# A change to a kernel

A Trainium2 kernel in raw Bass. Each change is traced through the code before it is run; then its result is given, and at the end why.

## The inputs

From the reference program:

~~~python
kernel_name = 'mk_adaln_ffn_d2_seqx_r4_3f4676'
~~~

The reference program's inputs, by name, type and shape:

~~~text
x: float32 [2, 1024, 256]
fside_16xSxS_0: float32 [16, 1024, 1024]
cond_64: float32 [2, 64]
mask_BxS_bk0: bool [2, 1024]
L0_cond_g_in: float32 [256]
L0_cond_null_attn_bias: float32 [16]
L0_cond_Wq: float32 [256, 1024]
L0_cond_Wkv: float32 [256, 128]
L0_cond_Wo: float32 [1024, 256]
L0_cond_g_out: float32 [256]
L0_ffn_weight: float32 [256, 256]
L1_cond_wt: float32 [8, 256]
L1_cond_wg: float32 [8, 64]
L1_cond_w_gate: float32 [8, 256, 128]
L1_cond_w_up: float32 [8, 256, 128]
L1_cond_w_down: float32 [8, 128, 256]
L1_cond_sw_gate: float32 [256, 256]
L1_cond_sw_up: float32 [256, 256]
L1_cond_sw_down: float32 [256, 256]
L1_ffn_ln1_weight: float32 [256]
L1_ffn_ln1_bias: float32 [256]
L1_ffn_ln2_weight: float32 [256]
L1_ffn_ln2_bias: float32 [256]
L1_ffn_qkv_weight: float32 [384, 256]
L1_ffn_proj_weight: float32 [256, 256]
L1_ffn_router_weight: float32 [8, 256]
L1_ffn_moe_w1: float32 [8, 256, 512]
L1_ffn_moe_w2: float32 [8, 512, 256]
~~~

## The kernel

This version passes the check below. Parts that the changes do not touch are left out, as marked.

~~~python
import concourse.bass as bass
from concourse import mybir
from contextlib import ExitStack
F32 = mybir.dt.float32
F32R = mybir.dt.float32r
BF16 = mybir.dt.bfloat16
U8 = mybir.dt.uint8
I32 = mybir.dt.int32
ALU = mybir.AluOpType
ACT = mybir.ActivationFunctionType
AX = mybir.AxisListType
P = 128
B, S, D = 2, 1024, 256
# ... lines 14 to 75 left out
        self.before = sbuf(st, "rt_before", [P, P], BF16)
# ... lines 77 to 92 left out
        self.earlier = sbuf(st, "rt_earlier", [1, E, E])
# ... lines 94 to 190 left out
def feed_forward_stage(nc, sbuf, psum, sem, aps, keep, ahead, routing, routed_rows, scattered):
# ... lines 192 to 195 left out
    with ExitStack() as st:
# ... lines 197 to 239 left out
        chosen_ready, counted, placed, rows_free, padding_ready, stored = (
            sem(f"ff_{n}") for n in ("chosen_ready", "counted", "placed", "rows_free", "padding_ready", "stored"))
# ... lines 242 to 247 left out
        with nc.Block() as block:
# ... lines 249 to 258 left out
            def _(pool):
                pool.memset(ones[:], 1.0).then_inc(ones_set, 1)
                pool.sem_inc(rows_free, 1)
                for it in range(B):
# ... lines 263 to 265 left out
                    if it:
# ... lines 267 to 269 left out
                        pool.sem_inc(rows_free, 1)
            @block.vector
            def _(dve):
# ... lines 273 to 300 left out
                with dve.Fori(0, B) as it:
# ... lines 302 to 340 left out
                    dve.wait_ge(rows_free, it + 1)
# ... lines 342 to 560 left out
def pair_attention_stage(nc, sbuf, psum, sem, aps, keep, routing, routed_rows, mixed, out):
# ... lines 562 to 564 left out
    with ExitStack() as st:
# ... lines 566 to 593 left out
        names = ("loaded step var_ready rstd_ready xh_ready turned lT_ready qkv_ready qkv_read prod_ready first_ready scores_ready "
                 "exp_ready attn_ready attnT_ready proj_ready ha_ready summed logits_ready logits_read gate_exp_ready "
                 "chosen_ready counted placed rows_free table_step table_ready stored mixed_in tiles_in").split()
        (loaded, step, var_ready, rstd_ready, xh_ready, turned, lT_ready, qkv_ready, qkv_read, prod_ready, first_ready, scores_ready,
         exp_ready, attn_ready, attnT_ready, proj_ready, ha_ready, summed, logits_ready, logits_read,
         gate_exp_ready, chosen_ready, counted, placed, rows_free, table_step, table_ready, stored, mixed_in, tiles_in) = (sem("pa_" + n) for n in names)
# ... lines 600 to 617 left out
        with nc.Block() as block:
# ... lines 619 to 649 left out
            def _(pool):
                pool.sem_inc(summed, 1)
                pool.sem_inc(rows_free, 1)
                def scatter(it):
# ... lines 654 to 656 left out
                    pool.sem_inc(rows_free, 1)
                def body(it, first):
                    for norm in range(2):
                        for r in range(2):
                            pool.wait_ge(var_ready, 4 * it + 2 * norm + r + 1)
                            pool.tensor_tensor(rstd[r][:], rstd[r][:], power4, ALU.pow).then_inc(rstd_ready, 1)
                        if norm == 0 and not first:
                            scatter(it - 1)
                    for r in range(2):
                        pool.wait_ge(ha_ready, 2 * it + r + 1)
                        pool.tensor_tensor(group_tiles(xs, it, r), group_tiles(xs, it, r),
                                           ha[r][:].rearrange("p (b i) d -> p b i d", b=B), ALU.add).then_inc(summed, 1)
                body(0, True)
                with pool.Fori(1, POS) as it:
                    body(it, False)
                pool.wait_ge(placed, POS)
                scatter_rows(pool, rt, range(EARLY), routed_rows, scattered)
            @block.vector
            def _(dve):
                yacc_f = flat(yacc)
                dve.tensor_copy(rt.carry[:], rt.slabs[:])
                with dve.Fori(0, POS) as it:
                    steps = Steps(PER_BODY)
                    dve.wait_ge(gate_exp_ready, it + 1)
                    dve.wait_ge(summed, 2 * it + 1)
                    dve.wait_ge(tiles_in, it + 1)
                    def moments(source, r):
                        for j in range(4):
                            last = dve.bn_stats(stats[r][:, j, :], source(j))
                        last.then_inc(step, steps.up())
                        dve.wait_ge(step, steps.here(it))
                        apart(dve, marks)
                        for j in range(4):
                            last = dve.bn_aggr(mv[r][:, j, :], stats[r][:, j, :])
                        last.then_inc(step, steps.up())
                        dve.wait_ge(step, steps.here(it))
                        dve.tensor_scalar(rstd[r][:], mv[r][:, :, 1], EPS, None, ALU.add).then_inc(var_ready, 1)
                    def normalise(source, r, norm, out):
                        dve.wait_ge(rstd_ready, 4 * it + 2 * norm + r + 1)
                        for j in range(4):
                            last = dve.tensor_scalar(out[r][:, j, 0:D], source(j), mv[r][:, j, 0:1], rstd[r][:, j:j + 1],
                                                     ALU.subtract, ALU.mult)
                        last.then_inc(xh_ready, 1)
                    for r in range(2):
                        moments(lambda j: yacc_f[:, tile(it, r, j)], r)
                    for r in range(2):
                        normalise(lambda j: yacc_f[:, tile(it, r, j)], r, 0, xh)
                    for r in range(2):
                        if r:
                            dve.wait_ge(attn_ready, 2 * it + r)
                        dve.wait_ge(qkv_read, 2 * it + r + 1)
                        for i in range(2):
                            for b in range(B):
                                last = dve.tensor_tensor(prod[:, i, b].rearrange("p (k r) d -> p k r d", k=KV),
                                                         by_kv(qkv(r, 1, i, 0)), heads(qkv(r, b, i, 1)), ALU.mult)
                        last.then_inc(step, steps.up())
                        dve.wait_ge(step, steps.here(it))
                        dve.tensor_reduce(score[r][:], prod[:], AX.X, ALU.add).then_inc(step, steps.up())
                        dve.wait_ge(step, steps.here(it))
                        dve.tensor_tensor(peak[r][:], score[r][:, :, 0, :], score[r][:, :, 1, :], ALU.max).then_inc(step, steps.up())
                        dve.wait_ge(step, steps.here(it))
                        dve.tensor_tensor(score[r][:], score[r][:], peak[r][:].unsqueeze(2).broadcast_to([P, 2, 2, H]),
                                          ALU.subtract).then_inc(scores_ready, 1)
                        dve.wait_ge(exp_ready, 2 * it + r + 1)
                        dve.tensor_tensor(peak[r][:], score[r][:, :, 0, :], score[r][:, :, 1, :], ALU.add).then_inc(step, steps.up())
                        dve.wait_ge(step, steps.here(it))
                        dve.reciprocal(peak[r][:], peak[r][:]).then_inc(step, steps.up())
                        dve.wait_ge(step, steps.here(it))
                        dve.tensor_tensor(score[r][:], score[r][:], peak[r][:].unsqueeze(2).broadcast_to([P, 2, 2, H]),
                                          ALU.mult).then_inc(step, steps.up())
                        dve.wait_ge(step, steps.here(it))
                        for i in range(2):
                            for b in range(B):
                                last = dve.tensor_tensor(prod[:, i, b].rearrange("p (k r) d -> p k r d", k=KV),
                                                         heads(qkv(r, b, i, 2)), per_head(score[r][:, i, b]), ALU.mult)
                        last.then_inc(prod_ready, 1)
                        dve.wait_ge(prod_ready, 2 * it + r + 1)
                        dve.tensor_tensor(attn[r][:, 2:4, :], prod[:, :, 0].rearrange("p i h d -> p i (h d)"),
                                          prod[:, :, 1].rearrange("p i h d -> p i (h d)"), ALU.add).then_inc(attn_ready, 1)
                    for r in range(2):
                        dve.wait_ge(proj_ready, 2 * it + r + 1)
                        dve.tensor_tensor(ha[r][:].rearrange("p (b i) d -> p b i d", b=B),
                                          p_ps[:].rearrange("p (b i) d -> p b i d", b=B),
# ... lines 740 to 747 stand in the diff
                                        rt.ids[:].rearrange("p (b i) -> p b i", b=B)[:, :, bass.ds(4 * it + 2 * r, 2)])
                    dve.wait_ge(logits_ready, 2 * it + 2)
                    dve.tensor_reduce(row[:].rearrange("p (r j) -> p r j", r=2), both_logits, AX.X, ALU.max).then_inc(step, steps.up())
                    dve.wait_ge(step, steps.here(it))
                    dve.tensor_tensor(by_group(gate), both_logits,
                                      row[:].rearrange("p (r j) -> p r j", r=2).unsqueeze(3).broadcast_to([P, 2, GROUP, E]),
                                      ALU.subtract).then_inc(logits_read, 1)
                    dve.wait_ge(gate_exp_ready, it + 2)
                    dve.tensor_reduce(row[:], gate[:], AX.X, ALU.add).then_inc(step, steps.up())
                    dve.wait_ge(step, steps.here(it))
                    dve.reciprocal(row[:], row[:]).then_inc(step, steps.up())
                    dve.wait_ge(step, steps.here(it))
                    dve.tensor_tensor(gate[:], gate[:], row[:].unsqueeze(2).broadcast_to([P, PAIR, E]),
                                      ALU.mult).then_inc(step, steps.up())
                    dve.wait_ge(step, steps.here(it))
                    gate_top_two(dve, step, steps, it, gate[:], (above[:], more[:], rt.ties[:], rt.rank[:]), rt.rows[:, :, D:D + E])
                    dve.tensor_scalar(rt.chosen[:], rt.rank[:], 1.5, None, ALU.is_lt).then_inc(chosen_ready, 1)
                    dve.wait_ge(counted, it + 1)
                    place_rows(dve, step, steps, it, rt, counts, totals).then_inc(placed, 1)
                    dve.wait_ge(placed, it + 1)
                    assert steps.n == PER_BODY, steps.n
                make_table(dve, rt, table_step, table_ready)
            @block.scalar
            def _(act):
                act.wait_ge(loaded, LOADS)
                act.sem_inc(gate_exp_ready, 1)
                with act.Fori(0, POS) as it:
                    def evacuate(r, norm, out, n):
                        for c in range(DC):
                            act.wait_ge(turned, 6 * DC * it + n + DC * r + c + 1)
                            if norm is None:
                                act.activation(out[r][:, c, :], x_ps[c][:], ACT.Copy).then_inc(attnT_ready, 1)
                            else:
                                act.activation(out[r][:, c, :], x_ps[c][:], ACT.Identity, scale=ln_w[norm][:, c:c + 1],
                                               bias=ln_b[norm][:, c:c + 1]).then_inc(lT_ready, 1)
                    for r in range(2):
                        evacuate(r, 0, lT, 0)
                    for r in range(2):
                        act.wait_ge(qkv_ready, 2 * it + r + 1)
                        for j in range(4):
                            last = act.activation(qkv_sb[r][:, j, :], q_ps[j][:, 0:QKV], ACT.Copy)
                        last.then_inc(qkv_read, 1)
                        act.wait_ge(qkv_read, 2 * it + r + 1)
                        for i in range(2):
                            last = act.activation(by_kv(attn[r][:, i, :]), heads(qkv(r, 0, i, 2)), ACT.Copy)
                        last.then_inc(first_ready, 1)
                        if r:
                            evacuate(0, None, attnT, 2 * DC)
                        act.wait_ge(scores_ready, 2 * it + r + 1)
                        act.activation(score[r][:], score[r][:], ACT.Exp, scale=HD ** -0.5).then_inc(exp_ready, 1)
                    evacuate(1, None, attnT, 2 * DC)
                    for r in range(2):
                        act.wait_ge(qkv_ready, 2 * it + 2)
                        evacuate(r, 1, lT, 4 * DC)
                    act.wait_ge(logits_read, it + 1)
                    act.activation(gate[:], gate[:], ACT.Exp).then_inc(gate_exp_ready, 1)
            @block.tensor
            def _(pe):
                pe.wait_ge(loaded, LOADS)
                with pe.Fori(0, POS) as it:
                    def turn(source, r, read):
                        for c in range(DC):
                            if read(c):
                                pe.wait_ge(*read(c))
                            for j in range(4):
                                last = pe.transpose(x_ps[c][:, P * j:P * j + P], source[r][:, j, P * c:P * c + P], ident)
                            last.then_inc(turned, 1)
                    for r in range(2):
                        pe.wait_ge(xh_ready, 4 * it + r + 1)
                        turn(xh, r, lambda c: (lT_ready, 4 * DC * it + c + 1) if r else None)
                    for r in range(2):
                        if r:
                            pe.wait_ge(qkv_read, 2 * it + r)
                        pe.wait_ge(lT_ready, 4 * DC * it + DC * (r + 1))
                        for j in range(4):
                            for c in range(DC):
                                last = pe.matmul(q_ps[j][:, 0:QKV], lT[r][:, c, P * j:P * j + P], w_qkv[:, c, :],
                                                 start=(c == 0), stop=(c == DC - 1))
                        last.then_inc(qkv_ready, 1)
                    for r in range(2):
                        pe.wait_ge(first_ready, 2 * it + r + 1)
                        pe.wait_ge(attn_ready, 2 * it + r + 1)
                        turn(attn, r, lambda c: (attnT_ready, 2 * DC * it + DC * (r - 1) + c + 1) if r else
                             (lT_ready, 4 * DC * it + DC + c + 1))
                        if r:
                            pe.wait_ge(ha_ready, 2 * it + r)
                        pe.wait_ge(attnT_ready, 2 * DC * it + DC * (r + 1))
                        for j in range(4):
                            for c in range(DC):
                                last = pe.matmul(p_ps[:, j, :], attnT[r][:, c, P * j:P * j + P], w_proj[:, c, :],
                                                 start=(c == 0), stop=(c == DC - 1))
                        last.then_inc(proj_ready, 1)
                    for r in range(2):
# ... lines 841 to 847 stand in the diff
                                last = pe.matmul(logits[r][:, j, :], lT[r][:, c, P * j:P * j + P],
                                                 w_router[:, c, :], start=(c == 0), stop=(c == DC - 1))
                        last.then_inc(logits_ready, 1)
                    pe.wait_ge(chosen_ready, it + 1)
                    count_chosen(pe, rt, counts, totals).then_inc(counted, 1)
def routed_mixture_stage(nc, sbuf, psum, sem, name, keep, ln, routing, routed_rows, target, late):
    ident, w_hi, w_lo, w_in, rows, rows_in, y, scattered = keep
    rt = routing
    HIDDEN, UP = (F2, F2) if ln else (M1, 2 * M1)
    FC = HIDDEN // P
    W1 = DC * UP
    HALF = BUFS // 2
    FULL = ROUTED // BUFS
    with ExitStack() as st:
        x = [sbuf(st, f"{name}x{i}", [P, DC, P]) for i in range(2)]
        x_hi = [sbuf(st, f"{name}x_hi{i}", [P, DC, P], F32R) for i in range(2)]
        x_lo = [sbuf(st, f"{name}x_lo{i}", [P, DC, P], F32R) for i in range(2)]
        h = [sbuf(st, f"{name}h{i}", [P, HIDDEN]) for i in range(2)]
        h_hi = [sbuf(st, f"{name}h_hi{i}", [P, FC, P], F32R) for i in range(2)]
        h_lo = [sbuf(st, f"{name}h_lo{i}", [P, FC, P], F32R) for i in range(2)]
        x_ps = psum(st, name + "x_ps", [P, DC, P])
        u_ps = [psum(st, f"{name}u_ps{i}", [P, CW]) for i in range(2)]
        h_ps = [psum(st, f"{name}h_ps{i}", [P, CW]) for i in range(2)]
        o_ps = [psum(st, f"{name}o_ps{i}", [P, CW]) for i in range(2)]
        marks, padded, loaded, w_hi_ready, w_lo_ready = (sem(name + n) for n in ("marks", "padded", "loaded", "w_hi_ready", "w_lo_ready"))
        x_turned, x_ready, x_hi_ready, x_lo_ready, up_ready, slope_ready, leaky_ready, h_ready, h_turned, h_hi_ready, h_lo_ready = (
            sem(name + n) for n in ("x_turned", "x_ready", "x_hi_ready", "x_lo_ready", "up_ready", "slope_ready", "leaky_ready",
                                    "h_ready", "h_turned", "h_hi_ready", "h_lo_ready"))
        down_ready, scaled = sem(name + "down_ready"), sem(name + "scaled")
        added = [sem(f"{name}added{i}") for i in range(2)]
        if ln:
            ln_w = sbuf(st, name + "ln_w", [P, DC])
            ln_b = sbuf(st, name + "ln_b", [P, DC])
        else:
            slope = [sbuf(st, f"{name}slope{i}", [P, M1]) for i in range(2)]
            leaky = [sbuf(st, f"{name}leaky{i}", [P, M1]) for i in range(2)]
        def bodies(eng, body):
            body(0)
            with eng.Fori(1, FULL) as g:
                body(g)
            body(FULL)
        def exists(g, k):
            return not isinstance(g, int) or BUFS * g + k < ROUTED
        def load(table, engine, g, n, most):
            if isinstance(g, int):
                n = min(n, ROUTED - BUFS * g)
            return nc.values_load_multi_w_load_instructions(table[0:1, bass.ds(BUFS * g, n)], engines=[engine],
                                                            min_val=0, max_val=most)[1]
        with nc.Block() as block:
            @block.sync
            def _(sp):
                if ln:
                    sp.dma_start(ln_w[:], ln[0]).then_inc(loaded, 16)
                    sp.dma_start(ln_b[:], ln[1]).then_inc(loaded, 16)
                if late:
                    store_padding(sp, rt, routed_rows, padded)
                    sp.wait_ge(padded, 16 * E)
                    sp.wait_ge(scattered, 16 * NT * TOP)
                def body(g):
                    at = load(rt.row_of, mybir.EngineType.SP, g, BUFS, E * SLAB + P * (SPARES - 1))
                    for k in range(BUFS):
                        if not exists(g, k):
                            continue
                        wait(sp, added[k % 2], 16 * (HALF * (g - 1) + k // 2 + 1))
                        sp.dma_start(rows[k], routed_rows[bass.ds(at[k], P), :]).then_inc(rows_in[k], 16)
                if late:
                    load_first_rows(sp, nc, rt, routed_rows, rows, rows_in)
                with sp.Fori(1, FULL) as g:
                    body(g)
                body(FULL)
            @block.gpsimd
            def _(pool):
                if late:
                    scatter_rows(pool, rt, range(EARLY, PAIR), routed_rows, scattered)
                def body(g):
                    clear = load(rt.clear_at, mybir.EngineType.Pool, g, BUFS, 16 * ROUTED)
                    for k in range(BUFS):
                        if not exists(g, k):
                            continue
                        wait(pool, added[k % 2], 16 * (HALF * g + k // 2))
# ... lines 928 to 1859 left out
~~~

## The check

Each version is built for the chip and then run in the instruction-level simulator with its race detector on. The run must end, and the outputs must be finite and agree with the reference within bounds. A version can fail by a data race, a semaphore race, a deadlock, NaN or inf, wrong values, a read of memory that it has not written, or a refusal by the build. The simulator fills memory that was never written with NaN and refuses most reads of bytes that still belong to an earlier tile. The race detector takes semaphore waits and drains, with what follows from them, as order. Queue order serves between TensorE's matmuls and transposes, except in the row-tile case below; on another engine it does not order a compute instruction's write after an earlier compute instruction's read, whatever the distance. It also counts as data races, when nothing orders them, two engines on one PSUM bank and 32-partition quadrant, reads included; two matmuls from different row tiles of one tiling mode into one bank and quadrant; and two Pool instructions in which different Q7 cores both read or both write the same 16 partitions, the cores being counted from each operand's start partition. A wait on an engine's compute instruction covers its earlier compute instructions. Most reads of SBUF or PSUM bytes last written under another tensor's name are refused, padding included.

## Change 1, to the kernel above

~~~diff
--- before.py
+++ after.py
@@ -740,8 +740,8 @@
                                           group_tiles(yacc, it, r), ALU.add).then_inc(ha_ready, 1)
                         dve.wait_ge(ha_ready, 2 * it + r + 1)
                         moments(lambda j: ha[r][:, j, :], r)
-                    dve.wait_ge(rows_free, it + 1)
-                    for r in range(2):
+                        if r == 0:
+                            dve.wait_ge(rows_free, it + 1)
                         normalise(lambda j: ha[r][:, j, :], r, 1, srow)
                     for r in range(2):
                         dve.tensor_copy(srow[r][:, :, D + E].bitcast(I32).rearrange("p (b i) -> p b i", b=B),
@@ -841,7 +841,8 @@
                         pe.wait_ge(xh_ready, 4 * it + 2 + r + 1)
                         turn(srow, r, lambda c: (lT_ready, 4 * DC * it + 2 * DC + c + 1) if r else
                              (attnT_ready, 2 * DC * it + DC + c + 1))
-                    for r in range(2):
+                        if r == 0:
+                            pe.wait_ge(ha_ready, 2 * it + 2)
                         pe.wait_ge(lT_ready, 4 * DC * it + 2 * DC + DC * (r + 1))
                         for j in range(4):
                             for c in range(DC):
~~~

### Trace

1. The diff, hunk by hunk.
 - DVE hunk: `dve.wait_ge(rows_free, it + 1)` moves inside the `for r` loop under `if r == 0`, and `normalise(..., r, 1, srow)` joins that loop. Touches `ha`, `mv`, `rstd`, `srow`, `rstd_ready`, `xh_ready`, `rows_free`.
 - PE hunk: the router matmuls join the `turn(srow, r, ...)` loop, with `pe.wait_ge(ha_ready, 2 * it + 2)` at r = 0. Touches `x_ps`, `lT`, `logits`, `lT_ready`, `logits_ready`.

2. DVE counts. At it = 0, r = 0, `moments` raises `var_ready` to 3, then `normalise` waits `rstd_ready` >= 3. Pool's norm = 1, r = 0 trip waits `var_ready` >= 3 and raises `rstd_ready` to 3, needing nothing from r = 1. At r = 1 the numbers are 4 and 4. At it = 5 they are 23 and 24. The last trip follows the same formula. `normalise` never calls `steps.up()`, so the step order and the `PER_BODY` assert keep their values.

3. Can the earlier `rows_free` wait stall? Pool starts it at 1 and `scatter(it - 1)` adds one before Pool's norm = 1 trips. The wait for it + 1 therefore needs the scatter of the previous trip's rows, which were placed before this trip began, and Pool's norm = 0 trips ahead of it, whose `var_ready` DVE has already raised. Pool reaches norm = 1 afterwards and serves `rstd_ready`. No cycle forms.

4. Does `srow[0]` get overwritten too early? Old readers are the scatter, covered by `rows_free`, and PE's `turn(srow, 0)` of the previous trip. That turn precedes the previous `logits_ready`, on which DVE waited at 2*(it-1) + 2. The write also now precedes `proj_ready` 2*it + 2, so `attn[1]` and `attnT[1]` may still be live; they are separate names in the printed lines, and their allocations are left out.

5. `mv`, `rstd`, `stats` and `ha` are indexed by r. `normalise` at r = 0 reads the index-0 set; the next work writes the index-1 set. `mv[0]` is covered by the `step` wait, `rstd[0]` by Pool's increment, `ha[0]` by `ha_ready`. The next trip's writes to index 0 come after `logits_ready`, which follows `xh_ready`, so the read-before-write order stands.

6. PE waits at it = 0. r = 0: `xh_ready` 3, `turn(srow, 0)` with `attnT_ready` DC + c + 1, then `ha_ready` 2, `lT_ready` 3*DC, four j of matmuls, `logits_ready` 1. r = 1: `xh_ready` 4, `turn(srow, 1)` with `lT_ready` 2*DC + c + 1, then 4*DC, `logits_ready` 2. ACT's `turned` thresholds run 4*DC + c + 1 and 5*DC + c + 1, and PE still raises `turned` in that order.

7. Could `ha_ready` >= 2 deadlock PE? DVE's second add needs `proj_ready` 2, already issued by PE above this loop, and before that `rstd_ready` 3 and `rows_free` 1 from Pool. None of these needs a router matmul or `logits_ready`. At it = 5 the wait is for 12, the second add of that trip. Closed by PE's own earlier `proj_ready`.

8. Which bank do the logits use? The allocation is left out. If they share `p_ps`, the old second `xh_ready` implied that DVE had finished both adds; the new first `xh_ready` (4*it + 3) implies only the add of r = 0. The Trainium skill on PSUM counts a PE write against a DVE read in one bank and quadrant as a collision, so this would bite, but `ha_ready` 2*it + 2 orders both reads first.

9. If they share `q_ps`, ACT's reads precede `lT_ready` 3*DC on its queue, and DVE's q/k/v operands come from the ACT copy `qkv_sb`. Could they share `x_ps`, where `turn(srow, 1)` would now overwrite `logits[0]`? The earlier order let `logits[0]` start at `lT_ready` 3*DC while ACT could still read the second turn from `x_ps`, which would itself collide; the passing kernel excludes it.

10. Does interleaving disturb accumulation? Each j group starts and stops before the next. The PSUM page of the Trainium skill says a first matmul clears bits and leaves data, so `logits[0]` survives the start flags of `logits[1]`. The turns go to `x_ps`.

11. Before ACT writes `lT[1]`, it has waited for `qkv_ready` 2*it + 2, so the old readers of `lT[1]` are finished. DVE reads `both_logits` only after `logits_ready` 2*it + 2.

12. Weighing: counts agree, no cycle appears, and no operand is new. The riskiest access is the earlier `logits[0]` write against the second `p_ps` read, closed by `pe.wait_ge(ha_ready, 2 * it + 2)`. The residue is the unprinted allocations. The forecast is a pass.

Verdict before the run: it passes the check (chance of passing: 88 in 100).

### Result

The version passed the check.

## Why change 1 passed

A near version failed with a data race:

~~~text
PsumBankConflict: PSUM bank conflict (core 0): PE WRITE(pa_p_ps) and the earlier DVE READ(pa_p_ps) both use PSUM bank 6, partitions 0-31, and nothing orders them: the earlier instruction is DVE instruction #2135 and engine PE is only synchronized with DVE instructions through #2134.
Prior Instruction I-11073 : DVE TensorTensor wait:S[pa_proj_ready]>=R[DVE_tmp_11009] out=[dt.float32@pa_ha1_set:[[1024, 128], [1, 1024]]] in=[dt.float32@pa_p_ps_set:[[1024, 128], [1, 1024]], dt.float32@yacc_set:R[DVE_tmp_10921][[4096, 128], [2048, 2], [1, 512]]] op=AluOpType.add  update:S[pa_ha_ready]++1
[cut]
~~~

From that version to this one:

~~~diff
--- before.py
+++ after.py
@@ -842,4 +842,6 @@
                         turn(srow, r, lambda c: (lT_ready, 4 * DC * it + 2 * DC + c + 1) if r else
                              (attnT_ready, 2 * DC * it + DC + c + 1))
+                        if r == 0:
+                            pe.wait_ge(ha_ready, 2 * it + 2)
                         pe.wait_ge(lT_ready, 4 * DC * it + 2 * DC + DC * (r + 1))
                         for j in range(4):
~~~

The place that could break is the first router matmul. Merging PE's loops puts the `logits[0]` matmuls before the `xh_ready` wait of r = 1. In the old code that second wait, `4 * it + 2 + r + 1` with r = 1, came after DVE's second `moments`, so both adds that read `p_ps` were finished before any router matmul. After the merge the first `xh_ready` covers only the add of r = 0, because `normalise` for r = 0 now runs before DVE's second add.

The line that restores the order is `pe.wait_ge(ha_ready, 2 * it + 2)`: the second add itself raises `ha_ready` to that value.

The near version lacks only this wait. Its message names a PE write and DVE's `TensorTensor` reading `pa_p_ps` into `pa_ha1_set`, the r = 1 add, both in bank 6, partitions 0-31, with PE synchronized one DVE instruction short. The PE write carries the name `pa_p_ps`, so the logits likely are a view of that tensor; the allocation is not printed.

The rule, from the check and the PSUM skill page, is that two engines on one bank and quadrant need an order, reads included. The wait cannot deadlock: the second add needs `proj_ready` at `2 * it + 2`, which PE issues before this loop, and before that `rstd_ready` and `rows_free` from Pool, and none of these needs a router matmul.

On a chip. No chip run of this version is shown, and a pass in the simulator leaves that open.

The trace in hindsight. Step 8 decided it, with step 7 closing the deadlock. Step 8 reasoned conditionally ("If they share `p_ps`"), since the allocation is left out; the near version's message supports that sharing.

Step 9 rested on left-out lines and leaned on "the passing kernel excludes it" for `x_ps`; the message makes that branch moot. Step 4 left the allocations of `attn` and `attnT` against `srow` open; the pass settles that for the simulator.

The recounted thresholds hold as formulas: `rstd_ready` 3 and 4 on the first trip, 23 and 24 at it = 5, `ha_ready` 2 and 12, `lT_ready` 3*DC and 4*DC. Steps 2 and 7 picked a trip that the loop likely does not reach: B * S = 2048 rows are 16 tiles of 128, and a trip handles two groups of four, which gives two trips. The formulas and the conclusions of those steps stand.

To carry over. When two engine loops are merged so that a matmul moves ahead of a later wait, list what that wait implied about other engines' reads of the matmul's PSUM bank, and check that a remaining or added wait covers the last such read.
